# A change to a kernel

A Trainium2 kernel in Tile for eight cores. Each change is traced through the code before it is run; then its result is given, and at the end why.

## The inputs

From the reference program:

~~~python
kernel_name = 'mk_conv_preact_d2_conv_nchw64_r2_66e8d2'
~~~

The reference program's inputs, by name, type and shape, before any split over the cores:

~~~text
x: bfloat16 [16, 32, 64, 64]
L0_conv_w: bfloat16 [32, 32, 3, 3]
L0_conv_b: bfloat16 [32]
L0_conv_w_child: bfloat16 [32, 32, 3, 3]
L0_conv_b_child: bfloat16 [32]
L0_conv_gate: bfloat16 [1]
L1_conv_dictionary: bfloat16 [512, 256]
~~~

## The kernel

This version passes the check below. Parts that the changes do not touch are left out, as marked.

~~~python
import numpy as np
import concourse.tile as tile
from concourse import bass, mybir
from concourse.alu_op_type import AluOpType as A
from concourse.libnrt import PhysicalAddress, get_dma_mask_from_physical, logical_to_physical_core_id
ACT = mybir.ActivationFunctionType
F32 = mybir.dt.float32
BF = mybir.dt.bfloat16
FR = mybir.dt.float32r
X = mybir.AxisListType.X
KMAX = 5
DEPS = 1e-5
def input_shard_spec():
    return {"x": (("core_a", "core_b", "hbm"), None, None, None)}
def _phys(logical, node_id_4):
    return logical_to_physical_core_id(logical, node_id_4, trn_type="TRN2")
def _mask(src, dst):
    return get_dma_mask_from_physical(src, dst)
def _consts():
    p = np.arange(128)
# ... lines 21 to 150 stand in the diff
                nv = st.tile([128, 1], F32, name="nv_" + tag)
                V.scalar_tensor_tensor(out=nv[:], in0=ms[:, 0:1], scalar=ms[:, 0:1], in1=ms[:, 1:2],
# ... lines 153 to 247 stand in the diff
                S.activation(absH[:], H[n][:], ACT.Abs)
                S.activation(sgn[:], H[n][:], ACT.Sign)
                scr = om.tile([128, 2, 256], F32, name=f"scr{n}", tag=f"scr{n}")
                for t in range(2):
                    V.tensor_tensor_reduce(out=scr[:, t, :], in0=absH[:, t, :], in1=nm[n][:, t, :],
                                           op0=A.mult, op1=A.max, scale=1.0, scalar=0.0,
                                           accum_out=mx[n][:, t, k:k + 1])
                    V.scalar_tensor_tensor(out=sig[n][k][:, t, :], in0=scr[:, t, :], scalar=mx[n][:, t, k:k + 1],
                                           in1=sgn[:, t, :], op0=A.is_equal, op1=A.mult)
                if k < KMAX - 1:
                    s2 = om.tile([128, 2, 256], BF, name=f"s2q{n}", tag=f"s2q{n}")
                    P.tensor_tensor(out=s2[:], in0=sig[n][k][:], in1=sig[n][k][:], op=A.mult)
                    P.tensor_tensor(out=nm[n][:], in0=nm[n][:], in1=s2[:], op=A.subtract)
                pt = pp.tile([128, 2, 2, 128], BF, name="pt", tag="pt", bufs=1)
                for t in range(2):
                    for c in range(2):
                        T.transpose(pt[:, c, t, :], sig[n][k][:, t, 128 * c:128 * c + 128], identb[:])
                S.copy(At[n][k][:], pt[:])
                a = At[n][k]
                e = om.tile([128, 2, KMAX], F32, name=f"e{n}", tag=f"e{n}", bufs=2)
                m = k
                if m:
                    pdg = pp.tile([128, 2, m, 32], F32, name="pdg", tag="pdg", bufs=2)
                    for t in range(2):
                        for c in range(2):
                            for j in range(m):
                                for g in range(4):
                                    T.matmul(pdg[32 * g:32 * g + 32, t, j, :], a[:, c, t, 32 * g:32 * g + 32],
                                             GA[n][j][:, c, t, 32 * g:32 * g + 32],
                                             start=(t == 0 and c == 0 and j == 0), stop=(c == 1),
                                             tile_position=(0, 32 * g), skip_group_check=True)
                if k < KMAX - 1:
                    pga = pp.tile([128, 2, 2, 128], F32, name="pga", tag="gg", bufs=3)
                    for c in range(2):
                        for c2 in range(2):
                            T.matmul(pga[:, c].rearrange("p a b -> p (a b)"), Ghi[:, c2, 128 * c:128 * c + 128],
                                     a[:, c2].rearrange("p a b -> p (a b)"),
                                     start=(c == 0 and c2 == 0), stop=c2 == 1, skip_group_check=True)
                    S.copy(GA[n][k][:], pga[:])
                    pgr = pp.tile([128, 2, 256], F32, name="pgr", tag="gg", bufs=3)
                    for t in range(2):
                        for i, (gg, c2) in enumerate(((Ghi, 0), (Ghi, 1), (Glo, 0), (Glo, 1))):
                            T.matmul(pgr[:, t, :], a[:, c2, t, :], gg[:, c2, :],
                                     start=(t == 0 and i == 0), stop=i == 3, skip_group_check=True)
                    S.copy(GR[n][k][:], pgr[:])
                if m == 0:
                    V.tensor_scalar(out=e[:, :, 0:1], in0=mx[n][:, :, 0:1], scalar1=-1.0, scalar2=None, op0=A.mult)
                else:
                    mk = om.tile([128, 2, m, 32], F32, name=f"mk{n}", tag=f"mk{n}{m}")
                    V.tensor_tensor(out=mk[:].rearrange("p t j q -> p (t j) q"),
                                    in0=pdg[:].rearrange("p t j q -> p (t j) q"),
                                    in1=m32.unsqueeze(1).to_broadcast([128, 2 * m, 32]), op=A.mult)
                    g = om.tile([128, 2, m], F32, name=f"g{n}", tag=f"g{n}{m}")
                    V.tensor_reduce(out=g[:], in_=mk[:], op=A.add, axis=X)
                    if m == 1:
                        b = g
                    else:
                        pr = om.tile([128, 2, m, m], F32, name=f"pr{n}", tag=f"pr{n}{m}")
                        V.tensor_tensor(out=pr[:], in0=Pm[n][:, :, :m, :m],
                                        in1=g[:].unsqueeze(2).to_broadcast([128, 2, m, m]), op=A.mult)
                        b = om.tile([128, 2, m], F32, name=f"b{n}", tag=f"b{n}{m}")
                        V.tensor_reduce(out=b[:], in_=pr[:], op=A.add, axis=X)
                    gb = om.tile([128, 2, m], F32, name=f"gb{n}", tag=f"gb{n}{m}")
                    V.tensor_tensor(out=gb[:], in0=g[:], in1=b[:], op=A.mult)
                    cc = om.tile([128, 2, 1], F32, name=f"cc{n}", tag=f"cc{n}")
                    if m == 1:
                        ww = gb
                    else:
                        ww = om.tile([128, 2, 1], F32, name=f"ww{n}", tag=f"ww{n}")
                        V.tensor_reduce(out=ww[:], in_=gb[:], op=A.add, axis=X)
                    V.tensor_scalar(out=cc[:], in0=ww[:], scalar1=1.0 - DEPS, scalar2=1.0, op0=A.min, op1=A.subtract)
                    rn = om.tile([128, 2, 1], F32, name=f"rn{n}", tag=f"rn{n}")
                    V.reciprocal(out=rn[:], in_=cc[:])
                    V.tensor_tensor(out=e[:, :, m:m + 1], in0=mx[n][:, :, k:k + 1], in1=rn[:], op=A.mult)
                    V.scalar_tensor_tensor(out=e[:, :, 0:m], in0=b[:], scalar=-1.0,
                                           in1=e[:, :, m:m + 1].to_broadcast([128, 2, m]), op0=A.mult, op1=A.mult)
                    if k < KMAX - 1:
                        vrow = Pm[n][:, :, m, 0:m]
                        P.tensor_tensor(out=vrow, in0=b[:], in1=rn[:].to_broadcast([128, 2, m]), op=A.mult)
                        P.tensor_copy(Pm[n][:, :, 0:m, m], vrow)
                        P.tensor_scalar(out=Pm[n][:, :, m, m:m + 1], in0=rn[:], scalar1=-1.0, scalar2=1.0,
                                        op0=A.mult, op1=A.mult)
                        o2 = om.tile([128, 2, m, m], F32, name=f"o2{n}", tag=f"o2{n}{m}")
                        for t in range(2):
                            P.tensor_tensor(out=o2[:, t], in0=Pm[n][:, t, m, 0:m].unsqueeze(2).to_broadcast([128, m, m]),
                                            in1=b[:, t].unsqueeze(1).to_broadcast([128, m, m]), op=A.mult)
                        P.tensor_tensor(out=Pm[n][:, :, 0:m, 0:m], in0=Pm[n][:, :, 0:m, 0:m], in1=o2[:], op=A.subtract)
                V.tensor_tensor(out=xg[n][:, :, 0:m + 1], in0=xg[n][:, :, 0:m + 1], in1=e[:, :, 0:m + 1], op=A.add)
                if k < KMAX - 1:
                    for t in range(2):
                        for j in range(m + 1):
                            dg = om.tile([128, 128], FR, name="dg", tag="dg", bufs=8)
                            if j % 2 == 0:
                                V.tensor_scalar(out=dg[:], in0=ident, scalar1=e[:, t, j:j + 1], scalar2=None, op0=A.mult)
                            else:
                                S.activation(dg[:], ident, ACT.Copy, scale=e[:, t, j:j + 1])
                            T.matmul(H[n][:, t, :], dg[:], GR[n][j][:, t, :], start=False, stop=j == m,
                                     skip_group_check=True)
            def finish(n):
                for t in range(2):
                    pc = pp.tile([128, 2, 128], F32, name="pc", tag="gg", bufs=3)
                    for j in range(KMAX):
                        dg = om.tile([128, 128], BF, name="dgb", tag="dgb", bufs=8)
                        V.tensor_scalar(out=dg[:], in0=identb[:], scalar1=xg[n][:, t, j:j + 1], scalar2=-1.0,
                                        op0=A.mult, op1=A.mult)
                        for c in range(2):
                            T.matmul(pc[:, c, :], sig[n][j][:, t, 128 * c:128 * c + 128], dg[:],
                                     start=(j == 0 and c == 0), stop=j == KMAX - 1, skip_group_check=True)
                    cf = om.tile([128, 2, 128], BF, name="cf", tag="cf", bufs=2)
                    S.copy(cf[:], pc[:])
                    po = pp.tile([128, 2, 4, 16, 4], F32, name="po", tag="pdg", bufs=2)
                    for c in range(2):
                        for q in range(4):
                            for j in range(4):
                                for g in range(4):
                                    T.matmul(po[32 * g:32 * g + 32, :, q, :, j], DT[:, c, j, q, :],
                                             cf[:, c, 32 * g:32 * g + 32].rearrange("p (a b) -> p a b", a=2),
                                             start=(c == 0 and q == 0 and j == 0), stop=c == 1,
                                             tile_position=(0, 32 * g), skip_group_check=True)
                    V.tensor_tensor(out=ob[n][:, t, :], in0=po[:].rearrange("p a b c d -> p (a b c d)"),
                                    in1=x1s[n][:, 2 * t:2 * t + 2].rearrange("p a b c -> p (a b c)"), op=A.add)
# ... lines 369 to 373 left out
        ev = [cst.tile([128, 7, 1024], BF, name=f"ev{n}") for n in range(2)]
        with tc.collective(replica_groups=[list(range(8))], shared_outs=[e_[:] for e_ in ev], sems=2) as cc:
            for n in range(2):
                src = ob[n][:].rearrange("p a b -> p (a b)")
                nc.scalar.dma_start(out=out[n].rearrange("c (g r) w -> g c (r w)", g=4), in_=src)
                for arm in tc.SwitchCoreId([mybir.EngineType.Pool, mybir.EngineType.SP], n=256):
# ... lines 380 to 382 left out
                    if rank == 0:
                        total = sum(bin(_mask(_phys(base + r, arm.node_id_4), root)).count("1")
# ... lines 385 to 392 left out
                    else:
                        pa = PhysicalAddress.from_phys(root, node_id=arm.node_id_4)
                        cc.remote_dma(ev[n][:, rank - 1, :], src, remote_sem=cc.sems[n], pid=pa.pnc,
                                      routing_id=pa.rid,
                                      dma_engine_mask=_mask(_phys(arm.logical, arm.node_id_4), root))
~~~

## The check

Each version is built for the chip and then run in the instruction-level simulator with its race detector on. The run must end, and the outputs must be finite and agree with the reference within bounds. A version can fail by a data race, a semaphore race, a deadlock, NaN or inf, wrong values, a read of memory that it has not written, or a refusal by the build. The simulator fills memory that was never written with NaN and refuses most reads of bytes that still belong to an earlier tile. Tile gives a tile its slot at its first write; tiles of one tag take their slots in the order in which the code first writes them, while other ready work may be reordered; a deadlock over slots is found when the kernel is built.

## Change 1, to the kernel above

~~~diff
--- before.py
+++ after.py
@@ -21,130 +21,141 @@
     ident = np.eye(128, dtype=np.float32)
     mean4 = (p[:, None] % 32 == p[None, :] % 32).astype(np.float32) * 0.25
     m32 = (p[:, None] % 32 == np.arange(32)[None, :]).astype(np.float32)
-    tie = np.broadcast_to((1.0 - np.arange(256) * 2.0**-22).astype(np.float32)[None], (128, 256))
-    return np.ascontiguousarray(np.concatenate([ident, mean4, m32, tie], axis=1))
+    return np.ascontiguousarray(np.concatenate([ident, mean4, m32], axis=1))
 def kernel(tc: tile.TileContext, ins: dict, outs: list) -> None:
     nc = tc.nc
     V, S, P, T = nc.vector, nc.scalar, nc.gpsimd, nc.tensor
     x = ins["x"]
     out = outs[0]
     table = nc.inline_tensor(_consts())
+    ties = nc.inline_tensor((1.0 - np.arange(256) * 2.0**-22).astype(np.float32)[None])
     from contextlib import ExitStack
     with ExitStack() as es:
         cst = es.enter_context(tc.sbuf_pool(name="cst", bufs=1))
-        wk = es.enter_context(tc.sbuf_pool(name="wk", bufs=2))
+        hp = es.enter_context(tc.psum_pool(name="hp", bufs=1))
+        H = [hp.tile([128, 2, 256], F32, name=f"H{n}") for n in range(2)]
         xr = [cst.tile([128, 16, 64], BF, name=f"xr{n}") for n in range(2)]
-        for n in range(2):
-            eng = nc.sync if n == 0 else nc.scalar
-            for q in range(4):
-                eng.dma_start(out=xr[n][32 * q:32 * q + 32, :, :],
-                              in_=x[n].rearrange("c (hb q) w -> q c hb w", q=4)[q])
-        ct = cst.tile([128, 544], F32, name="ct")
-        nc.gpsimd.dma_start(out=ct[:], in_=table[:, :])
         w0 = cst.tile([128, 2, 288], BF, name="w0")
         bb = cst.tile([128, 2], BF, name="bb")
         gt = cst.tile([128, 1], BF, name="gt")
+        ct = cst.tile([128, 288], F32, name="ct")
+        dr = cst.tile([128, 4, 256], BF, name="dr")
+        nm = [cst.tile([128, 2, 256], F32, name=f"nm{n}") for n in range(2)]
+        def load_w(eng, i, nm_):
+            eng.dma_start(out=w0[:, i, :], in_=ins[nm_][:].rearrange("o c a b -> o (c a b)")
+                          .unsqueeze(0).to_broadcast([4, 32, 288]))
+        def load_x(eng, n, q):
+            eng.dma_start(out=xr[n][32 * q:32 * q + 32, :, :],
+                          in_=x[n].rearrange("c (hb q) w -> q c hb w", q=4)[q])
+        nc.gpsimd.dma_start(out=gt[:], in_=ins["L0_conv_gate"][:].unsqueeze(0).to_broadcast([128, 1]))
+        load_w(nc.sync, 0, "L0_conv_w")
+        load_w(nc.scalar, 1, "L0_conv_w_child")
+        load_x(nc.sync, 0, 0)
+        load_x(nc.scalar, 0, 1)
+        load_x(nc.sync, 0, 2)
+        load_x(nc.scalar, 0, 3)
+        nc.sync.dma_start(out=ct[:], in_=table[:, :])
+        nc.sync.dma_start(out=dr[:], in_=ins["L1_conv_dictionary"][:].rearrange("(c q j) n -> q c (j n)", q=4, j=4))
         for q in range(4):
-            for i, nm in enumerate(("L0_conv_w", "L0_conv_w_child")):
-                nc.sync.dma_start(out=w0[32 * q:32 * q + 32, i, :],
-                                  in_=ins[nm][:].rearrange("o c a b -> o (c a b)"))
-            for i, nm in enumerate(("L0_conv_b", "L0_conv_b_child")):
-                nc.gpsimd.dma_start(out=bb[32 * q:32 * q + 32, i:i + 1], in_=ins[nm][:].unsqueeze(1))
-        nc.gpsimd.dma_start(out=gt[:], in_=ins["L0_conv_gate"][:].unsqueeze(0).to_broadcast([128, 1]))
-        dr = cst.tile([128, 4, 256], BF, name="dr")
-        for q in range(4):
-            nc.scalar.dma_start(out=dr[32 * q:32 * q + 32, :, :],
-                                in_=ins["L1_conv_dictionary"][:].rearrange("(c q j) n -> q c j n", q=4, j=4)[q])
+            load_x(nc.sync, 1, q)
+        for i, nm_ in enumerate(("L0_conv_b", "L0_conv_b_child")):
+            nc.gpsimd.dma_start(out=bb[:, i:i + 1], in_=ins[nm_][:].unsqueeze(1).unsqueeze(0).to_broadcast([4, 32, 1]))
+        for n in range(2):
+            nc.gpsimd.dma_start(out=nm[n][:], in_=ties[:, :].unsqueeze(1).to_broadcast([128, 2, 256]))
         ident = ct[:, 0:128]
         mean4 = ct[:, 128:256]
         m32 = ct[:, 256:288]
-        tie = ct[:, 288:544]
-        identb = cst.tile([128, 128], BF, name="identb")
-        V.tensor_copy(identb[:], ident)
-        onesr = cst.tile([128, 128], FR, name="onesr")
-        ones1 = cst.tile([128, 128], F32, name="ones1")
-        P.memset(ones1[:], 1.0)
-        S.copy(onesr[:], ones1[:])
         x1 = [cst.tile([128, 16, 64], F32, name=f"x1_{n}") for n in range(2)]
         z = [cst.tile([128, 2, 4, 4, 32], FR, name=f"z{n}") for n in range(2)]
         x1s = [cst.tile([128, 4, 4, 64], F32, name=f"x1s{n}") for n in range(2)]
         Dn = cst.tile([128, 4, 256], FR, name="Dn")
-        Dnb = cst.tile([128, 4, 256], BF, name="Dnb")
         DT = cst.tile([128, 2, 4, 4, 32], BF, name="DT")
         Ghi = cst.tile([128, 2, 256], BF, name="Ghi")
         Glo = cst.tile([128, 2, 256], BF, name="Glo")
         with ExitStack() as es2:
             st = es2.enter_context(tc.sbuf_pool(name="st", bufs=1))
             ps = es2.enter_context(tc.psum_pool(name="ps", bufs=1))
+            py = [[ps.tile([128, 8, 64], F32, name=f"py{n}{h}") for h in range(2)] for n in range(2)]
+            ones1 = cst.tile([128, 128], F32, name="ones1")
+            V.memset(ones1[:], 1.0)
+            wz = st.tile([128, 512], BF, name="wz")
+            V.memset(wz[:], 0.0)
+            epsb = cst.tile([128, 1], F32, name="epsb")
+            V.memset(epsb[:], 1e-5)
+            dummy = st.tile([128, 1], F32, name="dummy")
+            S.activation(dummy[:], epsb[:], ACT.Sigmoid)
+            Wx = st.tile([128, 3, 4, 32], FR, name="Wx")
+            W = st.tile([128, 3, 4, 32], FR, name="W3")
+            P.memset(W[:].bitcast(F32), 0.0)
+            P.memset(Wx[:].bitcast(F32), 0.0)
+            xn = [st.tile([128, 18, 68], FR, name=f"xn{n}") for n in range(2)]
+            for n in range(2):
+                P.memset(xn[n][:, 0, :].bitcast(F32), 0.0)
+                P.memset(xn[n][:, 17, :].bitcast(F32), 0.0)
+                P.memset(xn[n][:, 1:17, 0:2].bitcast(F32), 0.0)
+                P.memset(xn[n][:, 1:17, 66:68].bitcast(F32), 0.0)
+            def warm(count):
+                for _ in range(count):
+                    pw = ps.tile([128, 512], F32, name="pw", tag="big")
+                    T.matmul(pw[:], wz[:, 0:128], wz[:], start=True, stop=True)
+            warm(14)
             sg = st.tile([128, 1], F32, name="sg")
             S.activation(sg[:], gt[:], ACT.Sigmoid)
+            S.activation(dummy[:], epsb[:], ACT.Sqrt)
             wsum = st.tile([128, 2], F32, name="wsum")
-            for i in range(2):
-                V.tensor_reduce(out=wsum[:, i:i + 1], in_=w0[:, i, :], op=A.add, axis=X,
-                                apply_absolute_value=True)
-            psm = ps.tile([128, 2], F32, name="psm")
+            V.tensor_reduce(out=wsum[:, 0:1], in_=w0[:, 0, :], op=A.add, axis=X, apply_absolute_value=True)
+            wab = st.tile([128, 288], BF, name="wab")
+            S.activation(wab[:], w0[:, 1, :], ACT.Abs, accum_out=wsum[:, 1:2])
+            psm = ps.tile([128, 2], F32, name="psm", tag="sm")
             T.matmul(psm[:], ones1[:], wsum[:], start=True, stop=True)
             sc = st.tile([128, 2], F32, name="sc")
-            V.tensor_scalar(out=sc[:], in0=psm[:], scalar1=1.0 / (4 * 9216), scalar2=1e-5,
-                            op0=A.mult, op1=A.max)
             hs = st.tile([128, 2], F32, name="hs")
             nhs = st.tile([128, 2], F32, name="nhs")
-            V.tensor_scalar(out=hs[:], in0=sc[:], scalar1=0.5, scalar2=None, op0=A.mult)
-            V.tensor_scalar(out=nhs[:], in0=sc[:], scalar1=-0.5, scalar2=None, op0=A.mult)
+            V.tensor_scalar(out=nhs[:], in0=psm[:], scalar1=-0.5 / (4 * 9216), scalar2=-0.5e-5, op0=A.mult, op1=A.min)
+            V.tensor_scalar(out=hs[:], in0=psm[:], scalar1=0.5 / (4 * 9216), scalar2=0.5e-5, op0=A.mult, op1=A.max)
+            V.tensor_scalar(out=sc[:], in0=psm[:], scalar1=1.0 / (4 * 9216), scalar2=1e-5, op0=A.mult, op1=A.max)
             sc2 = st.tile([128, 1], F32, name="sc2")
             V.tensor_tensor(out=sc2[:], in0=sc[:, 1:2], in1=sg[:], op=A.mult)
             tern = []
-            for i in range(2):
-                wv = w0[:, i, :].rearrange("p (c t) -> p t c", t=9)
-                tn = st.tile([128, 9, 32], F32, name=f"tn{i}")
-                V.tensor_scalar(out=tn[:], in0=wv, scalar1=nhs[:, i:i + 1], scalar2=None, op0=A.is_lt)
-                tq = st.tile([128, 9, 32], F32, name=f"tq{i}")
-                V.scalar_tensor_tensor(out=tq[:], in0=wv, scalar=hs[:, i:i + 1], in1=tn[:],
+            for i in (1, 0):
+                tn = st.tile([128, 288], BF, name=f"tn{i}")
+                V.tensor_scalar(out=tn[:], in0=w0[:, i, :], scalar1=nhs[:, i:i + 1], scalar2=None, op0=A.is_lt)
+                tq = st.tile([128, 288], BF, name=f"tq{i}")
+                V.scalar_tensor_tensor(out=tq[:], in0=w0[:, i, :], scalar=hs[:, i:i + 1], in1=tn[:],
                                        op0=A.is_gt, op1=A.subtract)
                 tern.append(tq)
-            we = st.tile([128, 9, 32], F32, name="we")
-            V.tensor_scalar(out=we[:], in0=tern[1][:], scalar1=sc2[:], scalar2=None, op0=A.mult)
-            V.scalar_tensor_tensor(out=we[:], in0=tern[0][:], scalar=sc[:, 0:1], in1=we[:],
-                                   op0=A.mult, op1=A.add)
-            wt = st.tile([128, 9, 32], F32, name="wt")
-            V.transpose(wt[:].rearrange("p a b -> p (a b)"), we[:].rearrange("p a b -> p (a b)"))
-            W = st.tile([128, 6, 4, 32], FR, name="W")
-            P.memset(W[:].bitcast(F32), 0.0)
-            for q in range(4):
+            wc = st.tile([128, 288], F32, name="wc")
+            S.activation(wc[:], tern[0][:], ACT.Copy, scale=sc2[:])
+            we = st.tile([128, 3, 3, 32], F32, name="we")
+            V.scalar_tensor_tensor(out=we[:].rearrange("p a b c -> p (a b) c").rearrange("p t c -> p c t"),
+                                   in0=tern[1][:].rearrange("p (c t) -> p c t", t=9), scalar=sc[:, 0:1],
+                                   in1=wc[:].rearrange("p (c t) -> p c t", t=9), op0=A.mult, op1=A.add)
+            wt = st.tile([128, 3, 3, 32], F32, name="wt")
+            for dy in range(3):
+                V.transpose(wt[:, 2 - dy].rearrange("p a b -> p (a b)"), we[:, dy].rearrange("p a b -> p (a b)"))
+            def place(eng, dst, src):
+                if eng is S:
+                    S.copy(dst, src)
+                else:
+                    eng.tensor_copy(dst, src)
+            for q, eng in ((1, P), (2, S), (3, V), (0, P)):
                 sl = slice(32 * q, 32 * q + 32)
-                for dy in range(3):
-                    pi = q + 1 - dy
-                    src = wt[sl, 3 * dy:3 * dy + 3, :]
-                    if 0 <= pi <= 3:
-                        P.tensor_copy(W[sl, 0:3, pi, :], src)
-                    elif pi < 0:
-                        P.tensor_copy(W[sl, 3:6, 3, :], src)
-                    else:
-                        P.tensor_copy(W[sl, 3:6, 0, :], src)
+                lo, hi = max(q - 1, 0), min(q + 1, 3)
+                place(eng, W[sl, :, lo:hi + 1, :],
+                      wt[sl, lo + 1 - q:hi + 2 - q].rearrange("p y x c -> p x y c"))
+            P.tensor_copy(Wx[96:128, :, 0, :], wt[96:128, 2])
+            P.tensor_copy(Wx[0:32, :, 3, :], wt[0:32, 0])
             beff = st.tile([128, 1], F32, name="beff")
             V.scalar_tensor_tensor(out=beff[:], in0=bb[:, 1:2], scalar=sg[:], in1=bb[:, 0:1],
                                    op0=A.mult, op1=A.add)
-            dsq = st.tile([128, 4, 256], FR, name="dsq")
-            S.activation(dsq[:].rearrange("p a b -> p (a b)"), dr[:].rearrange("p a b -> p (a b)"), ACT.Square)
-            pn = ps.tile([128, 256], F32, name="pn")
-            for j in range(4):
-                T.matmul(pn[:], onesr[:], dsq[:, j, :], start=j == 0, stop=j == 3)
-            nrm = st.tile([128, 256], F32, name="nrm")
-            S.activation(nrm[:], pn[:], ACT.Sqrt)
-            V.tensor_scalar(out=nrm[:], in0=nrm[:], scalar1=1e-10, scalar2=None, op0=A.add)
-            inv = st.tile([128, 256], F32, name="inv")
-            V.reciprocal(out=inv[:], in_=nrm[:])
-            V.tensor_tensor(out=Dn[:], in0=dr[:], in1=inv[:].unsqueeze(1).to_broadcast([128, 4, 256]), op=A.mult)
-            S.copy(Dnb[:].rearrange("p a b -> p (a b)"), Dn[:].rearrange("p a b -> p (a b)").bitcast(F32))
-            py = [[ps.tile([128, 8, 64], F32, name=f"py{n}{h}") for h in range(2)] for n in range(2)]
-            xn = [st.tile([128, 16, 68], FR, name=f"xn{n}") for n in range(2)]
-            xe = [st.tile([128, 16, 68], FR, name=f"xe{n}") for n in range(2)]
-            for n in range(2):
-                P.memset(xe[n][:].bitcast(F32), 0.0)
-                P.memset(xn[n][:, :, 0:2].bitcast(F32), 0.0)
-                P.memset(xn[n][:, :, 66:68].bitcast(F32), 0.0)
-            def moments_to_affine(mv, tag):
-                pm = ps.tile([128, 2], F32, name="pm_" + tag, tag="pm")
+            identb = cst.tile([128, 128], BF, name="identb")
+            V.tensor_copy(identb[:], ident)
+            def affine(bs, tag):
+                mv = st.tile([128, 2], F32, name="mv_" + tag)
+                V.bn_aggr(out=mv[:], in_=bs[:].rearrange("p a b -> p (a b)"))
+                V.scalar_tensor_tensor(out=mv[:, 1:2], in0=mv[:, 0:1], scalar=mv[:, 0:1], in1=mv[:, 1:2],
+                                       op0=A.mult, op1=A.add)
+                pm = ps.tile([128, 2], F32, name="pm_" + tag, tag="sm")
                 T.matmul(pm[:], mean4, mv[:], start=True, stop=True)
                 ms = st.tile([128, 2], F32, name="ms_" + tag)
                 V.tensor_copy(ms[:], pm[:])
@@ -153,95 +164,125 @@
                                        op0=A.mult, op1=A.subtract)
                 ve = st.tile([128, 1], F32, name="ve_" + tag)
                 V.tensor_scalar(out=ve[:], in0=nv[:], scalar1=-1.0, scalar2=0.0, op0=A.mult, op1=A.max)
-                V.tensor_scalar(out=ve[:], in0=ve[:], scalar1=1e-5, scalar2=None, op0=A.add)
                 rs = st.tile([128, 1], F32, name="rs_" + tag)
-                S.activation(ve[:], ve[:], ACT.Sqrt)
+                S.activation(ve[:], ve[:], ACT.Sqrt, bias=epsb[:])
                 V.reciprocal(out=rs[:], in_=ve[:])
                 nb = st.tile([128, 1], F32, name="nb_" + tag)
                 V.scalar_tensor_tensor(out=nb[:], in0=ms[:, 0:1], scalar=-1.0, in1=rs[:],
                                        op0=A.mult, op1=A.mult)
                 return rs, nb
-            for n in range(2):
+            def norm1(n):
                 bs = st.tile([128, 2, 6], F32, name=f"bs{n}")
                 for h in range(2):
                     V.bn_stats(out=bs[:, h, :], in_=xr[n][:, 8 * h:8 * h + 8, :].rearrange("p a b -> p (a b)"))
-                mv = st.tile([128, 2], F32, name=f"mv{n}")
-                V.bn_aggr(out=mv[:], in_=bs[:].rearrange("p a b -> p (a b)"))
-                V.scalar_tensor_tensor(out=mv[:, 1:2], in0=mv[:, 0:1], scalar=mv[:, 0:1], in1=mv[:, 1:2],
-                                       op0=A.mult, op1=A.add)
-                rs, nb = moments_to_affine(mv, f"a{n}")
-                V.tensor_scalar(out=xn[n][:, :, 2:66], in0=xr[n][:], scalar1=rs[:], scalar2=nb[:],
+                rs, nb = affine(bs, f"a{n}")
+                V.tensor_scalar(out=xn[n][:, 1:10, 2:66], in0=xr[n][:, 0:9, :], scalar1=rs[:], scalar2=nb[:],
                                 op0=A.mult, op1=A.add)
-                S.activation(xe[n][96:128, 1:16, 2:66], xr[n][96:128, 0:15, :], ACT.Identity,
-                             bias=nb[96:128, :], scale=rs[96:128, :])
-                S.activation(xe[n][0:32, 0:15, 2:66], xr[n][0:32, 1:16, :], ACT.Identity,
-                             bias=nb[0:32, :], scale=rs[0:32, :])
-                sm = st.tile([128, 2, 2], F32, name=f"sm{n}")
+                S.activation(xn[n][:, 10:17, 2:66], xr[n][:, 9:16, :], ACT.Identity, bias=nb[:], scale=rs[:])
+            def conv(n):
                 for h in range(2):
-                    for m in range(6):
-                        src = (xn if m < 3 else xe)[n]
-                        dx = m % 3
-                        T.matmul(py[n][h][:], W[:, m, :, :].rearrange("p a b -> p (a b)"),
-                                 src[:, 8 * h:8 * h + 8, 1 + dx:65 + dx], start=m == 0, stop=m == 5)
-                    V.scalar_tensor_tensor(out=x1[n][:, 8 * h:8 * h + 8, :], in0=py[n][h][:], scalar=beff[:],
-                                           in1=xr[n][:, 8 * h:8 * h + 8, :], op0=A.add, op1=A.add,
-                                           accum_out=sm[:, h, 0:1])
-                    sq = st.tile([128, 512], BF, name="sq", tag="sq")
-                    S.activation(sq[:], x1[n][:, 8 * h:8 * h + 8, :].rearrange("p a b -> p (a b)"), ACT.Square,
-                                 accum_out=sm[:, h, 1:2])
-                s2 = st.tile([128, 2], F32, name=f"s2{n}")
-                V.tensor_tensor(out=s2[:], in0=sm[:, 0, :], in1=sm[:, 1, :], op=A.add)
-                V.tensor_scalar(out=s2[:], in0=s2[:], scalar1=1.0 / 1024, scalar2=None, op0=A.mult)
-                rs, nb = moments_to_affine(s2, f"b{n}")
+                    T.matmul(py[n][h][:], identb[:], xr[n][:, 8 * h:8 * h + 8, :], start=True, stop=False)
+                    for dx in range(3):
+                        T.matmul(py[n][h][:], W[:, dx].rearrange("p a b -> p (a b)"),
+                                 xn[n][:, 8 * h + 1:8 * h + 9, 1 + dx:65 + dx], start=False, stop=False)
+                    for dx in range(3):
+                        for r, s_ in ((96, 0), (0, 2)):
+                            T.matmul(py[n][h][:], Wx[r:r + 32, dx].rearrange("p a b -> p (a b)"),
+                                     xn[n][r:r + 32, 8 * h + s_:8 * h + 8 + s_, 1 + dx:65 + dx],
+                                     start=False, stop=dx == 2 and r == 0, tile_position=(r, 0))
+            def norm2(n):
+                bs = st.tile([128, 2, 6], F32, name=f"bt{n}")
+                for h in range(2):
+                    V.bn_stats(out=bs[:, h, :], in_=py[n][h][:].rearrange("p a b -> p (a b)"))
+                rs, nb = affine(bs, f"b{n}")
+                for h in range(2):
+                    for t in range(2):
+                        src = py[n][h][:].rearrange("p (g t a) (b j) -> p t g (a b) j", g=2, t=2, j=4)[:, t]
+                        dst = z[n][:, t, :, 2 * h:2 * h + 2].rearrange("p j g r -> p g r j")
+                        if h == 0:
+                            S.activation(dst, src, ACT.Identity, bias=nb[:], scale=rs[:])
+                        else:
+                            V.tensor_scalar(out=dst, in0=src, scalar1=rs[:], scalar2=nb[:], op0=A.mult, op1=A.add)
+            def correlate(n):
                 for t in range(2):
-                    V.tensor_scalar(out=z[n][:, t].rearrange("p j g r -> p g r j"),
-                                    in0=x1[n][:].rearrange("p (g t a) (b j) -> p t g (a b) j", g=4, t=2, j=4)[:, t],
-                                    scalar1=rs[:], scalar2=nb[:], op0=A.mult, op1=A.add)
+                    for j in range(4):
+                        T.matmul(H[n][:, t, :], z[n][:, t, j].rearrange("p g r -> p (g r)"),
+                                 Dn[:, j, :], start=(t == 0 and j == 0), stop=(j == 3), skip_group_check=True)
+            def residual(n):
+                for h in range(2):
+                    S.activation(x1[n][:, 8 * h:8 * h + 8, :], py[n][h][:], ACT.Identity, bias=beff[:])
                 for pi in range(4):
                     for g in range(4):
                         nc.sync.dma_start(
                             out=x1s[n][32 * g:32 * g + 32, :, pi, :],
                             in_=x1[n][32 * pi:32 * pi + 32, 4 * g:4 * g + 4, :])
+            norm1(0)
+            conv(0)
+            norm1(1)
+            dsq = st.tile([128, 4, 256], FR, name="dsq")
+            P.tensor_tensor(out=dsq[:], in0=dr[:], in1=dr[:], op=A.mult)
+            onesr = st.tile([128, 2], FR, name="onesr")
+            S.copy(onesr[:], ones1[:, 0:2])
+            pn = ps.tile([128, 2, 2], F32, name="pn", tag="sm")
             for c in range(2):
-                pg = ps.tile([128, 256], F32, name="pg", tag="pn")
                 for j in range(4):
-                    T.matmul(pg[:], Dn[:, j, 128 * c:128 * c + 128], Dn[:, j, :], start=j == 0, stop=j == 3)
-                Gf = st.tile([128, 256], F32, name="Gf", tag="Gf")
-                V.tensor_copy(Gf[:], pg[:])
-                V.scalar_tensor_tensor(out=Gf[:, 128 * c:128 * c + 128], in0=ident, scalar=DEPS,
-                                       in1=Gf[:, 128 * c:128 * c + 128], op0=A.mult, op1=A.add)
-                V.tensor_copy(Ghi[:, c, :], Gf[:])
-                V.tensor_tensor(out=Glo[:, c, :], in0=Gf[:], in1=Ghi[:, c, :], op=A.subtract)
-                pd = ps.tile([128, 512], BF, name="pd", tag="psm")
+                    T.matmul(pn[:, c, :], dsq[:, j, 128 * c:128 * c + 128], onesr[:],
+                             start=(c == 0 and j == 0), stop=j == 3, skip_group_check=True)
+            nrm = st.tile([128, 2], F32, name="nrm")
+            S.activation(nrm[:], pn[:, :, 0], ACT.Sqrt)
+            V.tensor_scalar(out=nrm[:], in0=nrm[:], scalar1=1e-10, scalar2=None, op0=A.add)
+            inv = st.tile([128, 2], F32, name="inv")
+            V.reciprocal(out=inv[:], in_=nrm[:])
+            pi_ = ps.tile([128, 2, 128], F32, name="pi_", tag="big")
+            for c in range(2):
+                di = st.tile([128, 128], F32, name="di", tag="di", bufs=2)
+                V.tensor_scalar(out=di[:], in0=ident, scalar1=inv[:, c:c + 1], scalar2=None, op0=A.mult)
+                T.matmul(pi_[:, c, :], ones1[:], di[:], start=True, stop=True)
+            invb = st.tile([128, 256], F32, name="invb")
+            S.copy(invb[:], pi_[:].rearrange("p a b -> p (a b)"))
+            for j in range(4):
+                P.tensor_tensor(out=Dn[:, j, :], in0=dr[:, j, :], in1=invb[:], op=A.mult)
+            norm2(0)
+            correlate(0)
+            conv(1)
+            norm2(1)
+            correlate(1)
+            pg = ps.tile([128, 2, 256], F32, name="pg", tag="big")
+            Gf = st.tile([128, 2, 256], F32, name="Gf")
+            eb = st.tile([128, 128], BF, name="eb")
+            P.tensor_scalar(out=eb[:], in0=ident, scalar1=DEPS, scalar2=None, op0=A.mult)
+            for c in range(2):
                 for j in range(4):
-                    T.transpose(pd[:, 128 * j:128 * j + 128], Dnb[:, j, 128 * c:128 * c + 128], identb[:])
-                S.copy(DT[:, c].rearrange("p a b c -> p (a b c)"), pd[:])
+                    T.matmul(pg[:, c, :], dr[:, j, 128 * c:128 * c + 128], dr[:, j, :],
+                             start=(c == 0 and j == 0), stop=j == 3, skip_group_check=True)
+                V.scalar_tensor_tensor(out=Gf[:, c, :], in0=pg[:, c, :], scalar=inv[:, c:c + 1], in1=invb[:],
+                                       op0=A.mult, op1=A.mult)
+            S.copy(Ghi[:], Gf[:])
+            P.tensor_tensor(out=Glo[:], in0=Gf[:], in1=Ghi[:], op=A.subtract)
+            for c in range(2):
+                P.tensor_tensor(out=Glo[:, c, 128 * c:128 * c + 128], in0=Glo[:, c, 128 * c:128 * c + 128],
+                                in1=eb[:], op=A.add)
+            residual(0)
+            residual(1)
+            for c in range(2):
+                pd = ps.tile([128, 512], BF, name="pd", tag="big")
+                for j in range(4):
+                    T.transpose(pd[:, 128 * j:128 * j + 128], dr[:, j, 128 * c:128 * c + 128], identb[:])
+                S.activation(DT[:, c].rearrange("p a b c -> p (a b c)"), pd[:], ACT.Copy, scale=inv[:, c:c + 1])
         ob = [cst.tile([128, 2, 512], BF, name=f"ob{n}") for n in range(2)]
         with ExitStack() as es3:
             om = es3.enter_context(tc.sbuf_pool(name="om", bufs=1))
-            hp = es3.enter_context(tc.psum_pool(name="hp", bufs=1))
             pp = es3.enter_context(tc.psum_pool(name="pp", bufs=1))
-            for n in range(2):
-                pass
-            H = [hp.tile([128, 2, 256], F32, name=f"H{n}") for n in range(2)]
             sig = [[om.tile([128, 2, 256], BF, name=f"sig{n}{k}") for k in range(KMAX)] for n in range(2)]
             At = [[om.tile([128, 2, 2, 128], BF, name=f"At{n}{k}") for k in range(KMAX)] for n in range(2)]
             GA = [[om.tile([128, 2, 2, 128], BF, name=f"GA{n}{k}") for k in range(KMAX - 1)] for n in range(2)]
             GR = [[om.tile([128, 2, 256], FR, name=f"GR{n}{k}") for k in range(KMAX - 1)] for n in range(2)]
-            nm = [om.tile([128, 2, 256], F32, name=f"nm{n}") for n in range(2)]
             mx = [om.tile([128, 2, KMAX], F32, name=f"mx{n}") for n in range(2)]
             xg = [om.tile([128, 2, KMAX], F32, name=f"xg{n}") for n in range(2)]
             Pm = [om.tile([128, 2, 4, 4], F32, name=f"Pm{n}") for n in range(2)]
             for n in range(2):
-                P.tensor_copy(nm[n][:], tie.unsqueeze(1).to_broadcast([128, 2, 256]))
                 P.memset(xg[n][:], 0.0)
                 P.memset(Pm[n][:], 1.0)
-            for n in range(2):
-                for h in range(2):
-                    for j in range(4):
-                        T.matmul(H[n][:, h, :],
-                                 z[n][:, h, j].rearrange("p g r -> p (g r)"),
-                                 Dn[:, j, :], start=(h == 0 and j == 0), stop=(j == 3), skip_group_check=True)
             def step(n, k):
                 absH = om.tile([128, 2, 256], F32, name=f"absH{n}", tag=f"absH{n}")
                 sgn = om.tile([128, 2, 256], BF, name=f"sgn{n}", tag=f"sgn{n}")
~~~

### Trace

1. Hunks in diff order.
- `_consts` drops `tie`; `ties` is a new DRAM table; `ct` shrinks from 544 to 288 columns; pool `wk` goes.
- `hp` with `H[0]`, `H[1]` opens early; `nm` moves to `cst` and is filled by DMA; loads are merged into broadcast DMAs.
- Weight path: `Wx`, a smaller `W`, padded `xn` [128,18,68], bf16 `tn`/`tq`, `wc`, `place`; PSUM tags `sm` and `big`; `warm(14)`.
- `xe` goes. `conv` gains an identity matmul and row-tiled matmuls `tile_position=(r, 0)` into `py`.
- `norm2` reads `py`; `correlate` moves ahead; Gram and `DT` come from `dr` scaled by `inv`; `residual` forms `x1`.

2. PSUM space. `H0` is 2·256·4 = 2048 bytes, one bank, so `hp` takes 2. In `ps`, four `py` tiles of 8·64·4 = 2048 bytes take 4, `big` takes 1 and `sm` 1: 8 in all. After `ps` closes, `pp` has `pt` 1, `pdg` 2, `gg` 3, which with `hp` is 8 again. The space fits exactly.

3. Do the single slots of `sm` and `big` form a cycle? `sm` is first written in the order psm, pm_a0, pm_a1, pn, pm_b0, pm_b1. Each is consumed by V or S operations that do not need a later `sm` tile: pn needs only `dsq` and `onesr`, and `norm2(0)` comes after `inv`. `big` runs pw ×14, pi_, pg, pd, pd; the pw tiles have one PE writer and no reader. pi_ needs `inv` from pn, and pg needs `dr`, with `inv` and `invb` already formed. No tile waits on a successor in its own tag.

4. New DMA shapes. `dr[:]` is [128,4,256] = 131072 elements; its source `q c (j n)` is [4,32,1024], also 131072, with partition 32q+c as before. `w0[:, i, :]` is [128,288] against [4,32,288]. The untouched store pairs `src` [128,1024] with `g c (r w)` [4,32,1024], so this kind of pairing is already accepted in the printed kernel. `nm` gets [128,2,256] from a [1,1,256] broadcast: the same numbers as `tie`, written before `step` reads them.

5. Are all bytes of `xn` written before `conv` reads? Memsets cover rows 0 and 17, and columns 0:2 and 66:68 of rows 1..16. `norm1` writes rows 1:10 on V and 10:17 on S, columns 2:66. The first edge read, h=0, s_=0, takes rows 0..7; the last, h=1, s_=2, takes rows 10..17, columns 1+dx to 65+dx, at most 67. `Wx` is zeroed, then partitions 96:128 and 0:32 are placed, and only those are read. All is written.

6. Weight algebra. `wt[:, 2 - dy]` makes y = 2-dy and the target phase q+1-dy = q-1+y. For q=0: lo=0, hi=1, y from 1 to 2, targets 0 and 1. For q=2: lo=1, hi=3, y 0..2. For q=3: lo=2, hi=3, y 0..1, leaving y=2 for `Wx[96:128, :, 0, :]`; q=0 leaves y=0 for `Wx[0:32, :, 3, :]`. Input phase 3 feeds the next block (s_=0 after padding) and phase 0 the previous one (s_=2). `tern` is filled in order (1, 0), so `tern[0]` is the child, scaled by `sc2`, and `tern[1]` takes `sc[:, 0:1]`. The convolution is the same.

7. Does normalising `py` without `beff` alter z? `beff` is constant per channel, and the affine removes the channel mean, so it cancels. The skip term arrives by `identb` times bf16 `xr`, exact. `residual` restores `beff` for `x1`. Values hold.

8. Gram: `dr`ᵀ`dr` times `inv[:, c]` times `invb` equals the normalised Gram apart from rounding; `eb` adds DEPS into `Glo`. `DT` partitions are atoms, so `scale=inv[:, c:c + 1]` is the right scalar. In pi_, the start of c=1 clears bits only, and c=0 is already complete. In pg only the first matmul starts, so c=1 overwrites cleared columns. `V.scalar_tensor_tensor` takes one PSUM tensor, pg; no GpSimd operand here is in PSUM.

9. Row tiles in `conv`. For n=0, h=0 the PE queue holds: identity (K=128, start), W dx 0..2 (K=128), then for dx=0 `Wx[96:128]` at (96, 0), then `Wx[0:32]` at (0, 0), and again for dx=1 and dx=2. All six write the whole `py[0][0]`, 128 partitions, 512 columns, one bank. Is anything placed between the write from row tile 96 and the next from row tile 0?
The loop `for r, s_ in ((96, 0), (0, 2)):` issues them back to back, and they share no SBUF bytes that force a wait. Both being matmuls on PE, Tile gives them queue order only.

10. Does queue order suffice? The Trainium skill's page "PSUM — Partial Sum Buffer" says different row tiles may not access one bank at the same time, that software must synchronise them, and that two writes from different row tiles of one tiling mode into one bank × quadrant raise `PSUM_COLLISION`: error 1004 at four or more fp32 columns. Here there are 512.
"TensorE: Matmul & The Clock Gate" says matmuls in distinct row groups run concurrently with starts about 4 ns apart; their in-order starts and ends do not separate the 512-column streams.
So (96, 0) and (0, 0) overlap in the bank of `py[0][0]`. The pair repeats five more times per (n, h) across boundaries such as dx=0 r=0 to dx=1 r=96, and in all four `py` banks. The old code used K=128 matmuls from `xe`, with no row tiles.

11. Existing tilings as contrast: `pdg` and `po` use `(0, 32 * g)`, column tiles on disjoint partitions, which may share a bank. They do not have this conflict.

12. Remaining places. `H` accumulates with start only at t=0, j=0; later `step` matmuls use `start=False` onto set bits, as intended. `cst` gains about 1 KiB net, while `om` loses the 4 KiB of `nm`; growth is small. Lines 369 to 373, 380 to 382 and 385 to 392 are left out and carry no weight here.

13. Weighing. Shapes, slots, values and initialisation close. The one fault found is two unordered row-tile writers accumulating into one PSUM bank, present at the first `conv(0)` on every schedule, because the pair is adjacent on PE and no wait separates it. What is uncertain is whether the detector models concurrency inside TensorE. The forecast is a race reported as a PSUM bank conflict on `py`.

Verdict before the run: it fails with a data race (chance of passing: 30 in 100).

### Result

The version failed with a data race.

~~~text
concourse.bass_interp.WorkerRaceCondition: Worker process crashed during simulation: 1 (exit code 1), 2 (exit code 1), 3 (exit code 1), 4 (exit code 1), 5 (exit code 1), 6 (exit code 1), 7 (exit code 1), 8 (exit code 1)
Worker 1 raised bass_rust.PsumBankConflict: PSUM bank conflict (core 0): PE WRITE(py00_146) and the earlier PE WRITE(py00_146) both use PSUM bank 2, partitions 0-31, and nothing orders them: the earlier instruction is PE instruction #38 and engine PE is only synchronized with PE instructions through #34. PSUM collision: two Tensor Engine matmuls from different row tiles (stationary operands at SBUF partitions 96 and 0, tiling mode 32x128) write the same PSUM bank quadrant (partitions 0-127 and 0-127) without ordering. The PE array runs different row tiles of one tiling mode concurrently; on tr [cut]
Prior Instruction I-268 :  PE Matmult wait:S[Pool_88]>=14 out=[dt.float32@py00_146_set:[[512, 128], [1, 512]]] in=[dt.float32r@xn0_162_set+117505:[[1224, 32], [68, 8], [1, 64]], dt.float32r@Wx_158_set+36864:[[384, 32], [1, 128]]] start_tensor_calc=False stop_tensor_calc=False tile_size=(32, 128) tile_position=(96, 0)  layer=timed_kernel
Current Instruction I-269 :  PE Matmult wait:S[Pool_88]>=15 out=[dt.float32@py00_146_set:[[512, 128], [1, 512]]] in=[dt.float32r@xn0_162_set+137:[[1224, 32], [68, 8], [1, 64]], dt.float32r@Wx_158_set:[[384, 32], [1, 128]]] start_tensor_calc=False stop_tensor_calc=False tile_size=(32, 128) tile_position=(0, 0)  layer=timed_kernel
Prior Instruction Traceback:
File "kernel.py", line 220, in kernel
conv(0)
File "kernel.py", line 190, in conv
T.matmul(py[n][h][:], Wx[r:r + 32, dx].rearrange("p a b -> p (a b)"),
~~~

## Trying a fix

Steps 9 and 10 found this fault. I-268 at tile_position (96, 0) and I-269 at (0, 0) are the dx=0 pair of `conv(0)`, h=0, writing py00 in PSUM bank 2. PE instruction #38 is the earlier one, I-268. The message is cut after "on tr".

~~~diff
--- before.py
+++ after.py
@@ -85,5 +85,5 @@
             dummy = st.tile([128, 1], F32, name="dummy")
             S.activation(dummy[:], epsb[:], ACT.Sigmoid)
-            Wx = st.tile([128, 3, 4, 32], FR, name="Wx")
+            Wx = st.tile([128, 6, 4, 32], FR, name="Wx")
             W = st.tile([128, 3, 4, 32], FR, name="W3")
             P.memset(W[:].bitcast(F32), 0.0)
@@ -144,6 +144,6 @@
                 place(eng, W[sl, :, lo:hi + 1, :],
                       wt[sl, lo + 1 - q:hi + 2 - q].rearrange("p y x c -> p x y c"))
-            P.tensor_copy(Wx[96:128, :, 0, :], wt[96:128, 2])
-            P.tensor_copy(Wx[0:32, :, 3, :], wt[0:32, 0])
+            P.tensor_copy(Wx[96:128, 0:3, 0, :], wt[96:128, 2])
+            P.tensor_copy(Wx[0:32, 3:6, 3, :], wt[0:32, 0])
             beff = st.tile([128, 1], F32, name="beff")
             V.scalar_tensor_tensor(out=beff[:], in0=bb[:, 1:2], scalar=sg[:], in1=bb[:, 0:1],
@@ -187,8 +187,8 @@
                                  xn[n][:, 8 * h + 1:8 * h + 9, 1 + dx:65 + dx], start=False, stop=False)
                     for dx in range(3):
-                        for r, s_ in ((96, 0), (0, 2)):
-                            T.matmul(py[n][h][:], Wx[r:r + 32, dx].rearrange("p a b -> p (a b)"),
-                                     xn[n][r:r + 32, 8 * h + s_:8 * h + 8 + s_, 1 + dx:65 + dx],
-                                     start=False, stop=dx == 2 and r == 0, tile_position=(r, 0))
+                        for w_, s_ in ((0, 0), (3, 2)):
+                            T.matmul(py[n][h][:], Wx[:, w_ + dx].rearrange("p a b -> p (a b)"),
+                                     xn[n][:, 8 * h + s_:8 * h + 8 + s_, 1 + dx:65 + dx],
+                                     start=False, stop=dx == 2 and s_ == 2)
             def norm2(n):
                 bs = st.tile([128, 2, 6], F32, name=f"bt{n}")
~~~

Every matmul into `py` now has K=128, so no two row tiles remain. Slots 0 to 2 of `Wx` are nonzero only on partitions 96 to 127, slots 3 to 5 only on 0 to 31; the other rows add zero times finite, written `xn`. `Wx` grows from 1536 to 3072 bytes per partition, which likely fits. The main risk is a later fault the first one hid, in the rewritten Gram, normalisation or merged DMAs. Chance of passing: 77 in 100.

The patched version passed the check.

The run confirms that with K=128 throughout `conv` the conflict on `py` is gone, and that the rewritten normalisation, Gram and DMAs agree with the reference within bounds; the patched version was not run on a chip. The patch cures the fault. It gives up the row tiles of the edge matmuls and 1536 bytes per partition. No other printed line sets row tiles, so none needs mending.

## Why change 1 failed

The rule stands in the message and on the Trainium skill's page "PSUM — Partial Sum Buffer": different row tiles of one tiling mode may not write one bank × quadrant at the same time, and software must order them. Queue order on PE does not. The kernel before the change used full-height `W[:, m, :, :]`, with `xe` carrying the shifted edge rows, so it had no row tiles.

The trace in hindsight. The forecast before the first run was right, by the right cause. Steps 9 and 10 decided it.

False: step 10, "The pair repeats five more times per (n, h)" is wrong on either reading. `dx` gives three (96, 0)/(0, 0) pairs, so two more after the first; counting the two `dx` boundaries there are five adjacent conflicts, so four more. Also false: step 12, "`cst` gains about 1 KiB net". Per partition `nm` adds 4096 bytes and `epsb` 32 with padding, while `ct` gives up 1024, `Dnb` 2048 and `onesr` 512, so the gain is 544 bytes; nothing turned on it. Step 13's "no wait separates it" holds only for waits on PE: I-269 carries `wait:S[Pool_88]>=15`, which counts Pool work and does not order it after the earlier PE write.

The failing run settles step 13's doubt: the detector does model concurrent row tiles. Step 3's finding that `sm` and `big` form no cycle is borne out, since simulation was reached. The pass of the patched version bears out the values of steps 6 to 8 within the check's bounds, which the first run had left uncompared. No verdict rested on left-out lines.

To carry over. When a change adds matmuls on fewer than 128 stationary rows at different `tile_position` rows, check whether two of them write one PSUM bank × quadrant with nothing but queue order between them; accumulation into a shared tile does not order them. Separate banks, full-height matmuls or a wait for the earlier write's completion each keep to the rule.
